# A change to a kernel

A Trainium2 kernel in raw Bass for eight cores. Each change is traced through the code before it is run; then its result is given, and at the end why.

## The inputs

From the reference program:

~~~python
kernel_name = 'mk_recurrent_d1_jaxref_2048_bf96e6'
def setup_inputs(seed: int = 0):
    np.random.seed(seed)
    _w = jnp.asarray
    def _L0_attn_setup():
        import jax, jax.numpy as jnp
        import numpy as np
        NUM_HEADS = 16
        ROPE_BASE = 10000.0
        def build_rope_cache(seq_len, n_elem):
            theta = 1.0 / ROPE_BASE ** (jnp.arange(0, n_elem, 2, dtype=jnp.float32) / n_elem)
            idx_theta = jnp.outer(jnp.arange(seq_len, dtype=jnp.float32), theta)
            return jnp.stack([jnp.cos(idx_theta), jnp.sin(idx_theta)], axis=-1)
        def apply_rope(x, rope):
            B, H, T, D = x.shape
            xt = x.transpose(0, 2, 1, 3)
            xs = xt.reshape(B, T, H, D // 2, 2)
            rc = rope[:T].reshape(1, T, 1, D // 2, 2)
            cos, sin = (rc[..., 0], rc[..., 1])
            x0, x1 = (xs[..., 0], xs[..., 1])
            out = jnp.stack([x0 * cos - x1 * sin, x1 * cos + x0 * sin], axis=-1)
            return out.reshape(B, T, H, D).transpose(0, 2, 1, 3)
        key = jax.random.key(seed)
        k1, k2, k3 = jax.random.split(key, 3)
        B, T, C = (2, 2048, 2048)
        x = jax.random.normal(k1, (B, T, C), dtype=jnp.float32)
        w_atten = jax.random.normal(k2, (3 * C, C), dtype=jnp.float32) * (1.0 / np.sqrt(C))
        w_proj = jax.random.normal(k3, (C, C), dtype=jnp.float32) * (1.0 / np.sqrt(C))
        return {'x': x, 'w_atten': w_atten, 'w_proj': w_proj}
    _L0_attn_in = _L0_attn_setup()
    def _L0_ffn_setup():
        import jax, jax.numpy as jnp
        import numpy as np
        def _sparsify_2to4(h):
            B, S, I = h.shape
            g = h.reshape(B, S, I // 4, 4)
            a = jnp.abs(g)
            _, idx = jax.lax.top_k(a, 2)
            pos = jnp.arange(4)
            mask = (pos == idx[..., 0:1]) | (pos == idx[..., 1:2])
            return (g * mask.astype(g.dtype)).reshape(B, S, I)
        key = jax.random.key(seed)
        k1, k2, k3, k4 = jax.random.split(key, 4)
        B, S, H, I = (4, 2048, 2048, 8192)
        x = jax.random.normal(k1, (B, S, H), dtype=jnp.float32)
        w_gate = jax.random.normal(k2, (H, I), dtype=jnp.float32) / np.sqrt(H)
        w_up = jax.random.normal(k3, (H, I), dtype=jnp.float32) / np.sqrt(H)
        w_down = jax.random.normal(k4, (I, H), dtype=jnp.float32) / np.sqrt(I)
        return {'x': x, 'w_gate': w_gate, 'w_up': w_up, 'w_down': w_down}
    _L0_ffn_in = _L0_ffn_setup()
    _d = {
        "L0_attn_x": _L0_attn_in["x"],
        "L0_attn_w_atten": _L0_attn_in["w_atten"],
        "L0_attn_w_proj": _L0_attn_in["w_proj"],
        "L0_ffn_w_gate": _L0_ffn_in["w_gate"],
        "L0_ffn_w_up": _L0_ffn_in["w_up"],
        "L0_ffn_w_down": _L0_ffn_in["w_down"],
    }
    _x0 = _d["L0_attn_x"]
    _d["L0_attn_x"] = jax.random.normal(jax.random.fold_in(jax.random.key(seed), 1), (4, 2048, 2048), dtype=_x0.dtype)
    del _x0
    return _d
~~~

## The kernel

This version passes the check below. Parts that the changes do not touch are left out, as marked.

~~~python
import numpy as np
import ml_dtypes
from contextlib import ExitStack
import concourse.bass as bass
import concourse.mybir as mybir
from concourse.bass_utils import run_bass_kernel_spmd
F32 = mybir.dt.float32
BF16 = mybir.dt.bfloat16
ALU = mybir.AluOpType
AF = mybir.ActivationFunctionType
B, T, C, H, D, I = 4, 2048, 2048, 16, 128, 8192
NF = C // 128
NT = T // 512
OWN = T // 2
NG = 8
NIP = I // 256
NIC = I // 128
EXP_BIAS = -2.0
EXP_SCALE = float(1.0 / np.sqrt(128.0))
LN_EPS = 1e-5
class Arena:
    def __init__(self, ap, cols):
        self.ap = ap
        self.cols = cols
        self.ptr = 0
        self.marks = []
    def alloc(self, f32cols, dtype=F32):
        f32cols = int(f32cols)
        a = self.ptr
        assert a + f32cols <= self.cols, f"arena overflow {a}+{f32cols}>{self.cols}"
        self.ptr = a + f32cols
        v = self.ap[:, a:a + f32cols]
        if dtype == BF16:
            v = v.bitcast(BF16)
        return v
    def mark(self):
        self.marks.append(self.ptr)
    def release(self):
        self.ptr = self.marks.pop()
SEMS = [
# ... lines 41 to 46 left out
    "dG0", "dG1", "dG2", "dG3", "v_gc", "p_gu", "a_si", "v_h", "a_hq", "v_hb", "v_ch", "p_tp",
    "v_te", "dHT0", "dHT1",
    "dHTB", "dWD0", "dWD1", "dWD2", "v_wd", "p_dn", "a_g", "dSI0", "dSI1", "dXI0", "dXI1",
    "v_c1", "v_c2", "dOUT0", "dOUT1",
]
def att_tiles():
    out = []
    had = {}
    for blk in range(4 * NG):
        a = blk % 2
        keys = list(range(0, 4 * a + 4)) + list(range(8, 8 + 4 * a + 4))
        for qi, qpos in enumerate(keys):
            slot = qi % 3
            out.append((blk, qi, len(keys), qpos, slot, had.get(slot)))
            had[slot] = len(out) - 1
    return out
def build_nc():
    nc = bass.Bass("TRN2", target_bir_lowering=False)
    xT = nc.dram_tensor("xT", [C, T], F32, kind="ExternalInput").ap()
    wqT = nc.dram_tensor("wqT", [C, C], F32, kind="ExternalInput").ap()
    wkT = nc.dram_tensor("wkT", [C, C], F32, kind="ExternalInput").ap()
    wvT = nc.dram_tensor("wvT", [C, C], F32, kind="ExternalInput").ap()
    wpT = nc.dram_tensor("wpT", [C, C], F32, kind="ExternalInput").ap()
    wgu = nc.dram_tensor("wgu", [C, 2 * I], F32, kind="ExternalInput").ap()
    wd = nc.dram_tensor("wd", [I, C], F32, kind="ExternalInput").ap()
    ropeC = nc.dram_tensor("ropeC", [128, T], F32, kind="ExternalInput").ap()
    ropeS = nc.dram_tensor("ropeS", [128, T], F32, kind="ExternalInput").ap()
    pmat = nc.dram_tensor("pmat", [128, 128], BF16, kind="ExternalInput").ap()
    ident = nc.dram_tensor("ident", [128, 128], BF16, kind="ExternalInput").ap()
    masks = nc.dram_tensor("masks", [128, 9 * 512], BF16, kind="ExternalInput").ap()
    out = nc.dram_tensor("out", [C, OWN], F32, kind="ExternalOutput").ap()
    d_y = nc.dram_tensor("d_y", [C, OWN], BF16).ap()
    d_s = nc.dram_tensor("d_s", [C, OWN], F32).ap()
    d_hT = nc.dram_tensor("d_hT", [128, NIC * OWN], BF16).ap()
    st = ExitStack()
    ARENA_COLS = 49088
    arena_t = st.enter_context(nc.sbuf_tensor("arena", [128, ARENA_COLS], F32))
    A = Arena(arena_t.ap(), ARENA_COLS)
    rcos = A.alloc(T // 2, BF16)
    rsin = A.alloc(T // 2, BF16)
    pm_sb = A.alloc(64, BF16)
    id_sb = A.alloc(64, BF16)
    mk_sb = A.alloc(9 * 256, BF16)
    ones_colb = A.alloc(1, BF16)
    ones_rowf = A.alloc(128)
    consts = A.alloc(2)
    A.mark()
    xn = A.alloc(NF * T // 2, BF16)
    xnv = xn[:].rearrange("p (c x) -> p c x", x=T)
    nc.const_aps.register(F32, EXP_BIAS, consts[:, 0:1])
    nc.const_aps.register(F32, LN_EPS, consts[:, 1:2])
    ps = [st.enter_context(nc.psum_tensor(f"ps{i}", [128, 512], F32)).ap()
# ... lines 99 to 113 left out
    xfv = [v[:].rearrange("p (c x) -> p c x", x=512) for v in x_f32]
# ... lines 115 to 141 left out
    A.mark()
    gstag2 = [A.alloc(NF * 128) for _ in range(4)]
    wgu_bf = [A.alloc(NF * 256, BF16) for _ in range(2)]
    sg2 = [A.alloc(256), A.alloc(256)]
    h_sb = A.alloc(8 * 512)
    hsq3 = [A.alloc(512) for _ in range(3)]
    hbf3 = [A.alloc(256, BF16) for _ in range(3)]
    thi = A.alloc(256)
    tlo = A.alloc(256)
    tu1 = A.alloc(128)
    tu2 = A.alloc(128)
    tm2 = A.alloc(128)
    tge = A.alloc(512)
    hsp3 = [A.alloc(256, BF16) for _ in range(3)]
    tpev2 = [A.alloc(256, BF16) for _ in range(2)]
    hv = h_sb[:].rearrange("p (t x) -> p t x", x=512)
    A.release()
    A.release()
    A.mark()
    hT_sb = A.alloc(NIC * 256, BF16)
    wd_st = [A.alloc(NIC * 64) for _ in range(3)]
    wd_b = [A.alloc(NIC * 64, BF16) for _ in range(2)]
    g2 = [A.alloc(512) for _ in range(2)]
    s_in = [A.alloc(512) for _ in range(2)]
    x_in = [A.alloc(512) for _ in range(2)]
    o_sb = [A.alloc(512) for _ in range(2)]
    hTv = hT_sb[:].rearrange("p (c x) -> p c x", x=512)
    A.release()
    S = {name: st.enter_context(nc.semaphore(name)) for name in SEMS}
    UNITS = [("k", h2, tile) for h2 in range(2) for tile in range(NT)] + \
            [("q", h2, tile) for h2 in range(2) for tile in range(2)]
    TILES = att_tiles()
    SBANK = [0, 1, 4]
    wgv = [w[:].rearrange("p (c d) -> p c d", d=512) for w in wgu_bf]
    wdbv = [w[:].rearrange("p (c d) -> p c d", d=128) for w in wd_b]
    def gu_bank_before(n):
        tc = n % 8
        return n - 6 if tc >= 6 else n - 2 if tc < 2 else n - 8
    def prog_sync(e):
# ... lines 181 to 185 left out
        for tt in range(NT):
# ... lines 187 to 212 left out
        for cs4 in range(4):
# ... lines 214 to 216 left out
            e.dma_start(out=wstag3[:].rearrange("p (c d) -> p c d", d=512),
                        in_=src).then_inc(S["dWP0" if cs4 % 2 == 0 else "dWP1"], 16)
        for ip in range(NIP):
            for qt in range(4):
                if ip == 0 and qt == 0:
                    e.wait_ge(S["p_pj"], 32)
                    e.wait_ge(S["a_se"], 32)
                    e.wait_ge(S["v_wp"], 4)
                if ip >= 1:
                    e.wait_ge(S["v_gc"], 4 * (ip - 1) + qt + 1)
                srcw = wgu[:, ip * 512 + qt * 128:ip * 512 + (qt + 1) * 128] \
                    .rearrange("(c p) d -> p c d", p=128)
                e.dma_start(out=gstag2[qt][:].rearrange("p (c d) -> p c d", d=128),
                            in_=srcw).then_inc(S[f"dG{qt}"], 16)
        for sweep in range(2):
            if sweep == 0:
                e.wait_ge(S["dHT0"], 16 * 64)
                e.wait_ge(S["dHT1"], 16 * 64)
                e.wait_ge(S["v_ch"], 7 * 128)
                e.wait_ge(S["v_h"], 256)
                e.wait_ge(S["v_te"], 128)
                e.wait_ge(S["p_gu"], 256)
            else:
                e.wait_ge(S["p_dn"], 16)
            e.dma_start(out=hTv, in_=d_hT[:].rearrange("p (c x) -> p c x", x=OWN)
                        [:, :, sweep * 512:(sweep + 1) * 512]).then_inc(S["dHTB"], 16)
            for fc in range(NF):
                for hf in range(2):
                    n = 2 * (NF * sweep + fc) + hf
                    if n >= 3:
                        e.wait_ge(S["v_wd"], n - 2)
                    srcw = wd[hf * (I // 2):(hf + 1) * (I // 2),
                              fc * 128:(fc + 1) * 128].rearrange("(c p) d -> p c d", p=128)
                    e.dma_start(out=wd_st[n % 3][:].rearrange("p (c d) -> p c d", d=128),
                                in_=srcw).then_inc(S[f"dWD{n % 3}"], 16)
    def prog_tensor(e):
        e.wait_ge(S["v_const"], 4)
        for tt in range(NT):
# ... lines 255 to 277 left out
        def swap(u):
            e.wait_ge(S["a_r"], u + 1)
            if u:
                e.wait_ge(S["v_m2"], u)
            e.matmul(ps[6][:], pm_sb[:], kraw2[u % 2][:], start=True, stop=True).then_inc(S["p_sw"])
# ... lines 283 to 304 left out
        for g in range(NG):
            for ui, (kind, h2, tile) in enumerate(UNITS):
# ... lines 307 to 313 left out
                for f in range(NF):
                    mm = e.matmul(ps[4 + ui % 2][:], w[:, f, h2 * 128:(h2 + 1) * 128],
                                  xnv[:, f, tile * 512:(tile + 1) * 512],
                                  start=(f == 0), stop=(f == NF - 1))
                mm.then_inc(S["p_u"])
                if ui >= 1:
                    swap(u - 1)
            swap(12 * g + 11)
            e.wait_ge(S["v_wc"], 3 * g + 2)
            for tc in range(16):
# ... lines 324 to 327 left out
                for f in range(NF):
                    mm = e.matmul(ps[4 + tc % 2][:, 0:256], xnv[:, f, tc * 128:(tc + 1) * 128],
                                  wvv[:, f, :], start=(f == 0), stop=(f == NF - 1))
                mm.then_inc(S["p_v"])
            e.wait_ge(S["v_ro"], 12 * (g + 1))
            e.wait_ge(S["a_ve"], 16 * (g + 1))
# ... lines 334 to 353 left out
        for k in range(32):
# ... lines 355 to 363 left out
            for yc in range(NF):
                mm = e.matmul(ps[k % 4][:], wpv[:, yc, cc * 128:(cc + 1) * 128],
                              yav[:, yc, tt2 * 512:(tt2 + 1) * 512],
                              start=(yc == 0), stop=(yc == NF - 1))
            mm.then_inc(S["p_pj"])
        def transposes(c):
            e.wait_ge(S["v_ch"], 7 * c + 7)
            if c >= 2:
                e.wait_ge(S["v_te"], c - 1)
            for icl in range(4):
                mm = e.transpose(ps[6 + c % 2][:].bitcast(BF16)[:, icl * 128:(icl + 1) * 128],
                                 hsp3[c % 3][:, icl * 128:(icl + 1) * 128], id_sb[:])
            mm.then_inc(S["p_tp"])
        for n in range(8 * NIP):
            ip, tc = n // 8, n % 8
            if tc == 0:
                e.wait_ge(S["v_gc"], 4 * (ip + 1))
            if n < 8:
                e.wait_ge(S["a_se"], 32)
            if gu_bank_before(n) >= 0:
                e.wait_ge(S["v_h"], gu_bank_before(n) + 1)
            for f in range(NF):
                mm = e.matmul(ps[tc % 6][:], xnv[:, f, tc * 128:(tc + 1) * 128],
                              wgv[ip % 2][:, f, :], start=(f == 0), stop=(f == NF - 1))
            mm.then_inc(S["p_gu"])
            s = 8 * (ip // 2) + tc
            if ip % 2 == 1 and s >= 3:
                transposes(s - 3)
        for c in range(125, 128):
            transposes(c)
        for k in range(2 * NF):
            if k % NF == 0:
                e.wait_ge(S["dHTB"], 16 * (k // NF + 1))
            e.wait_ge(S["v_wd"], 2 * k + 2)
            if k >= 2:
                e.wait_ge(S["a_g"], k - 1)
            for ic in range(NIC):
                mm = e.matmul(ps[k % 2][:], wdbv[k % 2][:, ic, :], hTv[:, ic, :],
                              start=(ic == 0), stop=(ic == NIC - 1))
            mm.then_inc(S["p_dn"])
    def prog_scalar(e):
        e.wait_ge(S["v_const"], 4)
        for tt in range(NT):
# ... lines 407 to 440 left out
        for k in range(32):
            e.wait_ge(S["p_pj"], k + 1)
            if k:
                e.wait_ge(S["dS"], 16 * k)
            e.copy(s_stage[:], ps[k % 4][:]).then_inc(S["a_se"])
        e.wait_ge(S["dS"], 16 * 32)
        for n in range(8 * NIP):
            ip, tc = n // 8, n % 8
            e.wait_ge(S["p_gu"], n + 1)
            if n >= 2:
                e.wait_ge(S["v_h"], n - 1)
            e.activation(sg2[tc % 2][:], ps[tc % 6][:, 0:256], AF.Silu).then_inc(S["a_si"])
            if ip % 2 == 1:
                s = 8 * (ip // 2) + tc
                e.wait_ge(S["v_h"], n + 1)
                if s >= 3:
                    e.wait_ge(S["v_ch"], 7 * (s - 3) + 6)
                e.activation(hsq3[s % 3][:], hv[:, tc, :], AF.Square).then_inc(S["a_hq"])
        e.wait_ge(S["p_tp"], 128)
        for k in range(2 * NF):
            e.wait_ge(S["p_dn"], k + 1)
            if k >= 2:
                e.wait_ge(S["v_c1"], k - 1)
            e.activation(g2[k % 2][:], ps[k % 2][:], AF.Silu).then_inc(S["a_g"])
    def prog_vector(e):
# ... lines 466 to 473 left out
        for tt in range(NT):
# ... lines 475 to 509 left out
            e.tensor_tensor(xnv[:, :, tt * 512:(tt + 1) * 512], xfv[tt % 2], rb3,
                            ALU.mult).then_inc(S["v_xn"])
        def rope(u):
            kind, h2, tile = UNITS[u % 12]
            g = u // 12
            e.wait_ge(S["a_r"], u + 1)
            if u:
                e.wait_ge(S["v_ro"], u)
            e.tensor_tensor(rt1[:], kraw2[u % 2][:], rcos[:, tile * 512:(tile + 1) * 512],
                            ALU.mult).then_inc(S["v_m1"])
            e.wait_ge(S["p_sw"], u + 1)
            e.tensor_tensor(rt2[:], ps[6][:], rsin[:, tile * 512:(tile + 1) * 512],
                            ALU.mult).then_inc(S["v_m2"])
            if kind == "k":
                dst = kh[:, h2 * T + tile * 512:h2 * T + (tile + 1) * 512]
            else:
                dst = qh[:, h2 * OWN + tile * 512:h2 * OWN + (tile + 1) * 512]
            e.wait_ge(S["v_m1"], u + 1)
            e.wait_ge(S["v_m2"], u + 1)
            if g:
                e.wait_ge(S["p_rp"], 4 * g)
            e.tensor_tensor(dst, rt1[:], rt2[:], ALU.add).then_inc(S["v_ro"])
# ... lines 532 to 555 left out
        for cs4 in range(4):
# ... lines 557 to 560 left out
            else:
                e.wait_ge(S["p_pj"], 8 * (cs4 - 1))
            e.tensor_copy(wp_bf[cs4 % 2][:], wstag3[:]).then_inc(S["v_wp"])
        def cast_gu(ip):
            for qt in range(4):
                e.wait_ge(S[f"dG{qt}"], 16 * (ip + 1))
                if qt == 0 and ip < 2:
                    e.wait_ge(S["a_se"], 32)
                    e.wait_ge(S["dS"], 16 * 32)
                elif qt == 0:
                    e.wait_ge(S["p_gu"], 8 * (ip - 1))
                e.tensor_copy(wgv[ip % 2][:, :, qt * 128:(qt + 1) * 128],
                              gstag2[qt][:].rearrange("p (c d) -> p c d", d=128)).then_inc(S["v_gc"])
        def sparsify(c):
            hsq = hsq3[c % 3]
            q4 = hsq[:].rearrange("p (g x) -> p g x", x=4)
            q2 = hsq[:].rearrange("p (g x) -> p g x", x=2)
            hi2 = thi[:].rearrange("p (g x) -> p g x", x=2)
            lo2 = tlo[:].rearrange("p (g x) -> p g x", x=2)
            e.wait_ge(S["a_hq"], c + 1)
            if c:
                e.wait_ge(S["v_ch"], 7 * c)
            e.tensor_tensor(thi[:], q2[:, :, 0], q2[:, :, 1], ALU.max).then_inc(S["v_ch"])
            e.tensor_tensor(tlo[:], q2[:, :, 0], q2[:, :, 1], ALU.min).then_inc(S["v_ch"])
            e.wait_ge(S["v_ch"], 7 * c + 1)
            e.tensor_tensor(tu1[:], hi2[:, :, 0], hi2[:, :, 1], ALU.min).then_inc(S["v_ch"])
            e.wait_ge(S["v_ch"], 7 * c + 2)
            e.tensor_tensor(tu2[:], lo2[:, :, 0], lo2[:, :, 1], ALU.max).then_inc(S["v_ch"])
            e.wait_ge(S["v_ch"], 7 * c + 4)
            e.tensor_tensor(tm2[:], tu1[:], tu2[:], ALU.max).then_inc(S["v_ch"])
            m2b = tm2[:].unsqueeze(2).broadcast_to((128, 128, 4))
            e.wait_ge(S["v_ch"], 7 * c + 5)
            e.tensor_tensor(tge[:].rearrange("p (g x) -> p g x", x=4), q4, m2b,
                            ALU.is_ge).then_inc(S["v_ch"])
            e.wait_ge(S["v_ch"], 7 * c + 6)
            if c >= 3:
                e.wait_ge(S["p_tp"], c - 2)
            e.tensor_tensor(hsp3[c % 3][:], hbf3[c % 3][:], tge[:], ALU.mult).then_inc(S["v_ch"])
        def evacuate(c):
            e.wait_ge(S["p_tp"], c + 1)
            if c >= 2:
                e.wait_ge(S[f"dHT{c % 2}"], 16 * (c // 2))
            e.tensor_copy(tpev2[c % 2][:], ps[6 + c % 2][:].bitcast(BF16)[:, 0:512]).then_inc(S["v_te"])
        cast_gu(0)
        cast_gu(1)
        for n in range(8 * NIP):
            ip, tc = n // 8, n % 8
            s = 8 * (ip // 2) + tc
            e.wait_ge(S["a_si"], n + 1)
            if ip >= 2:
                e.wait_ge(S["a_hq"], 8 * (ip // 2 - 1) + tc + 1)
                e.wait_ge(S["v_hb"], 8 * (ip // 2 - 1) + tc + 1)
            half = hv[:, tc, (ip % 2) * 256:(ip % 2 + 1) * 256]
            e.tensor_tensor(half, sg2[tc % 2][:], ps[tc % 6][:, 256:512], ALU.mult).then_inc(S["v_h"])
            if ip % 2 == 1:
                e.wait_ge(S["v_h"], n + 1)
                if s >= 3:
                    e.wait_ge(S["v_ch"], 7 * (s - 2))
                e.tensor_copy(hbf3[s % 3][:], hv[:, tc, :]).then_inc(S["v_hb"])
                if s >= 2:
                    sparsify(s - 2)
                if s >= 3:
                    evacuate(s - 3)
            if tc == 7 and ip + 2 < NIP:
                cast_gu(ip + 2)
        sparsify(126)
        sparsify(127)
        evacuate(125)
        evacuate(126)
        evacuate(127)
        def cast_down(k):
            for hf in range(2):
                n = 2 * k + hf
                e.wait_ge(S[f"dWD{n % 3}"], 16 * (n // 3 + 1))
                if k >= 2:
                    e.wait_ge(S["p_dn"], k - 1)
                e.tensor_copy(wdbv[k % 2][:, hf * (NIC // 2):(hf + 1) * (NIC // 2), :],
                              wd_st[n % 3][:].rearrange("p (c d) -> p c d", d=128)).then_inc(S["v_wd"])
        for k in range(2 * NF):
            cast_down(k)
# ... lines 641 to 643 left out
            if k >= 2:
                e.wait_ge(S[f"dOUT{b}"], 16 * (k // 2))
            e.tensor_tensor(o_sb[b], s_in[b], g2[b][:], ALU.mult).then_inc(S["v_c1"])
            e.wait_ge(S["v_c1"], k + 1)
            e.wait_ge(S[f"dXI{b}"], 16 * (k // 2 + 1))
            e.tensor_tensor(o_sb[b], o_sb[b], x_in[b], ALU.add).then_inc(S["v_c2"])
        e.wait_ge(S["dOUT0"], 16 * NF)
        e.wait_ge(S["dOUT1"], 16 * NF)
    def prog_gpsimd(e):
        for blk in range(4 * NG):
            head, a = blk // 2, blk % 2
            e.wait_ge(S["v_y"], blk + 1)
            e.dma_start(out=d_y[head * 128:(head + 1) * 128, a * 512:(a + 1) * 512],
                        in_=y_sb[:]).then_inc(S["dY"], 16)
        for k in range(32):
            c_chunk, tt2 = k // 2, k % 2
            e.wait_ge(S["a_se"], k + 1)
            e.dma_start(out=d_s[c_chunk * 128:(c_chunk + 1) * 128, tt2 * 512:(tt2 + 1) * 512],
                        in_=s_stage[:]).then_inc(S["dS"], 16)
        d_hTv = d_hT[:].rearrange("p (c x) -> p c x", x=OWN)
        for c in range(128):
            ipg2, tc = c // 8, c % 8
            e.wait_ge(S["v_te"], c + 1)
            e.dma_start(out=d_hTv[:, ipg2 * 4:(ipg2 + 1) * 4, tc * 128:(tc + 1) * 128],
                        in_=tpev2[c % 2][:].rearrange("p (c x) -> p c x", x=128)
                        ).then_inc(S[f"dHT{c % 2}"], 16)
        e.wait_ge(S["p_gu"], 256)
        e.wait_ge(S["v_ch"], 7 * 128)
        for k in range(2 * NF):
            sweep, fc, b = k // NF, k % NF, k % 2
            rows = slice(fc * 128, (fc + 1) * 128)
            cols = slice(sweep * 512, (sweep + 1) * 512)
            if k >= 2:
                e.wait_ge(S[f"dOUT{b}"], 16 * (k // 2))
            e.dma_start(out=s_in[b], in_=d_s[rows, cols]).then_inc(S[f"dSI{b}"], 16)
            e.dma_start(out=x_in[b], in_=xT[rows, cols]).then_inc(S[f"dXI{b}"], 16)
            e.wait_ge(S["v_c2"], k + 1)
            e.dma_start(out=out[rows, cols], in_=o_sb[b]).then_inc(S[f"dOUT{b}"], 16)
# ... lines 682 to 689 left out
def _host_stage(x_full, w_atten, w_proj, w_gate, w_up, w_down):
# ... lines 691 to 697 left out
    wgu = np.empty((C, 2 * I), dtype=np.float32)
    for ip in range(NIP):
        wgu[:, ip * 512:ip * 512 + 256] = w_gate[:, ip * 256:(ip + 1) * 256]
        wgu[:, ip * 512 + 256:(ip + 1) * 512] = w_up[:, ip * 256:(ip + 1) * 256]
# ... lines 702 to 708 left out
    for core in range(8):
# ... lines 710 to 734 left out
        in_maps.append({
            "xT": xTc,
            "wqT": wqT, "wkT": wkT, "wvT": wvT, "wpT": wpT,
            "wgu": wgu, "wd": np.ascontiguousarray(w_down),
# ... lines 739 to 762 left out
~~~

## The check

Each version is built for the chip and then run in the instruction-level simulator with its race detector on. The run must end, and the outputs must be finite and agree with the reference within bounds. A version can fail by a data race, a semaphore race, a deadlock, NaN or inf, wrong values, a read of memory that it has not written, or a refusal by the build. The simulator fills memory that was never written with NaN and refuses most reads of bytes that still belong to an earlier tile.

## Change 1, to the kernel above

~~~diff
--- before.py
+++ after.py
@@ -13,8 +13,10 @@
 NT = T // 512
 OWN = T // 2
 NG = 8
-NIP = I // 256
+NGB = I // 512
 NIC = I // 128
+NGU = 8 * NGB
+NPIECE = NGU + 64
 EXP_BIAS = -2.0
 EXP_SCALE = float(1.0 / np.sqrt(128.0))
 LN_EPS = 1e-5
@@ -44,10 +46,10 @@
     "dW0", "dW1", "dW2", "v_wc", "p_u", "a_r", "p_sw", "v_m1", "v_m2", "v_ro", "p_v", "a_ve",
     "p_s", "a_e", "p_den", "p_pv", "v_rcp", "p_rp", "a_rpe", "v_y", "dY",
     "dYB", "dWP0", "dWP1", "v_wp", "p_pj", "a_se", "dS",
-    "dG0", "dG1", "dG2", "dG3", "v_gc", "p_gu", "a_si", "v_h", "a_hq", "v_hb", "v_ch", "p_tp",
-    "v_te", "dHT0", "dHT1",
-    "dHTB", "dWD0", "dWD1", "dWD2", "v_wd", "p_dn", "a_g", "dSI0", "dSI1", "dXI0", "dXI1",
-    "v_c1", "v_c2", "dOUT0", "dOUT1",
+    "dWS0", "dWS1", "dWS2", "a_wc", "p_gt", "p_up", "a_si", "v_h", "a_hq", "a_hb", "v_ch",
+    "dSP0", "dSP1", "dHR0", "dHR1", "dHR2", "dHR3",
+    "p_dp", "p_dg", "a_g", "dSI0", "dSI1", "dXI0", "dXI1",
+    "v_c1", "v_c2", "dOUT0", "dOUT1", "dOUT2", "dOUT3",
 ]
 def att_tiles():
     out = []
@@ -67,8 +69,8 @@
     wkT = nc.dram_tensor("wkT", [C, C], F32, kind="ExternalInput").ap()
     wvT = nc.dram_tensor("wvT", [C, C], F32, kind="ExternalInput").ap()
     wpT = nc.dram_tensor("wpT", [C, C], F32, kind="ExternalInput").ap()
-    wgu = nc.dram_tensor("wgu", [C, 2 * I], F32, kind="ExternalInput").ap()
-    wd = nc.dram_tensor("wd", [I, C], F32, kind="ExternalInput").ap()
+    wgu = nc.dram_tensor("wgu", [NGU, 128, 2048], F32, kind="ExternalInput").ap()
+    wd = nc.dram_tensor("wd", [64, 128, 2048], F32, kind="ExternalInput").ap()
     ropeC = nc.dram_tensor("ropeC", [128, T], F32, kind="ExternalInput").ap()
     ropeS = nc.dram_tensor("ropeS", [128, T], F32, kind="ExternalInput").ap()
     pmat = nc.dram_tensor("pmat", [128, 128], BF16, kind="ExternalInput").ap()
@@ -77,22 +79,23 @@
     out = nc.dram_tensor("out", [C, OWN], F32, kind="ExternalOutput").ap()
     d_y = nc.dram_tensor("d_y", [C, OWN], BF16).ap()
     d_s = nc.dram_tensor("d_s", [C, OWN], F32).ap()
-    d_hT = nc.dram_tensor("d_hT", [128, NIC * OWN], BF16).ap()
+    d_hT = nc.dram_tensor("d_hT", [128, 32 * OWN], BF16).ap()
     st = ExitStack()
     ARENA_COLS = 49088
     arena_t = st.enter_context(nc.sbuf_tensor("arena", [128, ARENA_COLS], F32))
     A = Arena(arena_t.ap(), ARENA_COLS)
+    ones_colb = A.alloc(1, BF16)
+    ones_rowf = A.alloc(128)
+    consts = A.alloc(2)
+    A.ptr = 256
+    xn_h = [A.alloc(NF * OWN // 2, BF16) for _ in range(2)]
+    RING = 256 + NF * OWN // 2
     rcos = A.alloc(T // 2, BF16)
     rsin = A.alloc(T // 2, BF16)
     pm_sb = A.alloc(64, BF16)
     id_sb = A.alloc(64, BF16)
     mk_sb = A.alloc(9 * 256, BF16)
-    ones_colb = A.alloc(1, BF16)
-    ones_rowf = A.alloc(128)
-    consts = A.alloc(2)
-    A.mark()
-    xn = A.alloc(NF * T // 2, BF16)
-    xnv = xn[:].rearrange("p (c x) -> p c x", x=T)
+    xnv = [v[:].rearrange("p (c x) -> p c x", x=OWN) for v in xn_h]
     nc.const_aps.register(F32, EXP_BIAS, consts[:, 0:1])
     nc.const_aps.register(F32, LN_EPS, consts[:, 1:2])
     ps = [st.enter_context(nc.psum_tensor(f"ps{i}", [128, 512], F32)).ap()
@@ -139,44 +142,44 @@
     s_stage = A.alloc(512)
     yav = y_all[:].rearrange("p (c x) -> p c x", x=OWN)
     A.release()
-    A.mark()
-    gstag2 = [A.alloc(NF * 128) for _ in range(4)]
-    wgu_bf = [A.alloc(NF * 256, BF16) for _ in range(2)]
-    sg2 = [A.alloc(256), A.alloc(256)]
-    h_sb = A.alloc(8 * 512)
-    hsq3 = [A.alloc(512) for _ in range(3)]
-    hbf3 = [A.alloc(256, BF16) for _ in range(3)]
-    thi = A.alloc(256)
-    tlo = A.alloc(256)
-    tu1 = A.alloc(128)
-    tu2 = A.alloc(128)
-    tm2 = A.alloc(128)
-    tge = A.alloc(512)
-    hsp3 = [A.alloc(256, BF16) for _ in range(3)]
-    tpev2 = [A.alloc(256, BF16) for _ in range(2)]
-    hv = h_sb[:].rearrange("p (t x) -> p t x", x=512)
-    A.release()
-    A.release()
-    A.mark()
-    hT_sb = A.alloc(NIC * 256, BF16)
-    wd_st = [A.alloc(NIC * 64) for _ in range(3)]
-    wd_b = [A.alloc(NIC * 64, BF16) for _ in range(2)]
-    g2 = [A.alloc(512) for _ in range(2)]
+    A.ptr = RING
+    wst = [A.alloc(2048) for _ in range(3)]
+    wbf = [A.alloc(1024, BF16) for _ in range(5)]
+    hT = [A.alloc(512, BF16) for _ in range(32)]
+    WORK = A.ptr
+    q_sb = [A.alloc(4 * 512) for _ in range(2)]
+    hbf = [A.alloc(4 * 256, BF16) for _ in range(2)]
+    hi = A.alloc(2 * 512)
+    lo = A.alloc(2 * 512)
+    h_sb = [A.alloc(512) for _ in range(2)]
+    sg = [A.alloc(512) for _ in range(2)]
+    hspill = [A.alloc(4 * 256, BF16) for _ in range(2)]
+    qv = [v[:].rearrange("p (r x) -> p r x", x=512) for v in q_sb]
+    hbv = [v[:].rearrange("p (r x) -> p r x", x=512) for v in hbf]
+    hiv = hi[:].rearrange("p (r x) -> p r x", x=512)
+    lov = lo[:].rearrange("p (r x) -> p r x", x=512)
+    mkv = lo[:].bitcast(BF16).rearrange("p (r x) -> p r x", x=512)
+    hspv = [v[:].rearrange("p (r x) -> p r x", x=512) for v in hspill]
+    hT_lo = A.ap[:, RING + 3 * 2048 + 5 * 1024:WORK].bitcast(BF16).rearrange("p (c x) -> p c x", x=OWN)
+    A.ptr = 256
+    hT += [A.alloc(512, BF16) for _ in range(16)]
+    A.ptr = WORK
+    hT += [A.alloc(512, BF16) for _ in range(16)]
+    hT_mid = A.ap[:, 256:256 + 16 * 512].bitcast(BF16)
+    hT_hi = A.ap[:, WORK:WORK + 16 * 512].bitcast(BF16)
+    g4 = [A.alloc(512) for _ in range(4)]
     s_in = [A.alloc(512) for _ in range(2)]
     x_in = [A.alloc(512) for _ in range(2)]
-    o_sb = [A.alloc(512) for _ in range(2)]
-    hTv = hT_sb[:].rearrange("p (c x) -> p c x", x=512)
-    A.release()
     S = {name: st.enter_context(nc.semaphore(name)) for name in SEMS}
     UNITS = [("k", h2, tile) for h2 in range(2) for tile in range(NT)] + \
             [("q", h2, tile) for h2 in range(2) for tile in range(2)]
     TILES = att_tiles()
     SBANK = [0, 1, 4]
-    wgv = [w[:].rearrange("p (c d) -> p c d", d=512) for w in wgu_bf]
-    wdbv = [w[:].rearrange("p (c d) -> p c d", d=128) for w in wd_b]
-    def gu_bank_before(n):
-        tc = n % 8
-        return n - 6 if tc >= 6 else n - 2 if tc < 2 else n - 8
+    def wait_piece_free(e, n):
+        if n < NGU:
+            e.wait_ge(S["p_up"], 2 * (n // 2) + 2)
+        else:
+            e.wait_ge(S["p_dp"], n - NGU + 1)
     def prog_sync(e):
         e.dma_start(out=cst32[:, 0:T], in_=ropeC[:]).then_inc(S["dRC"], 16)
         e.dma_start(out=cst32[:, T:2 * T], in_=ropeS[:]).then_inc(S["dRS"], 16)
@@ -216,39 +219,12 @@
             src = wpT[:, cs4 * 512:(cs4 + 1) * 512].rearrange("(c p) d -> p c d", p=128)
             e.dma_start(out=wstag3[:].rearrange("p (c d) -> p c d", d=512),
                         in_=src).then_inc(S["dWP0" if cs4 % 2 == 0 else "dWP1"], 16)
-        for ip in range(NIP):
-            for qt in range(4):
-                if ip == 0 and qt == 0:
-                    e.wait_ge(S["p_pj"], 32)
-                    e.wait_ge(S["a_se"], 32)
-                    e.wait_ge(S["v_wp"], 4)
-                if ip >= 1:
-                    e.wait_ge(S["v_gc"], 4 * (ip - 1) + qt + 1)
-                srcw = wgu[:, ip * 512 + qt * 128:ip * 512 + (qt + 1) * 128] \
-                    .rearrange("(c p) d -> p c d", p=128)
-                e.dma_start(out=gstag2[qt][:].rearrange("p (c d) -> p c d", d=128),
-                            in_=srcw).then_inc(S[f"dG{qt}"], 16)
-        for sweep in range(2):
-            if sweep == 0:
-                e.wait_ge(S["dHT0"], 16 * 64)
-                e.wait_ge(S["dHT1"], 16 * 64)
-                e.wait_ge(S["v_ch"], 7 * 128)
-                e.wait_ge(S["v_h"], 256)
-                e.wait_ge(S["v_te"], 128)
-                e.wait_ge(S["p_gu"], 256)
-            else:
-                e.wait_ge(S["p_dn"], 16)
-            e.dma_start(out=hTv, in_=d_hT[:].rearrange("p (c x) -> p c x", x=OWN)
-                        [:, :, sweep * 512:(sweep + 1) * 512]).then_inc(S["dHTB"], 16)
-            for fc in range(NF):
-                for hf in range(2):
-                    n = 2 * (NF * sweep + fc) + hf
-                    if n >= 3:
-                        e.wait_ge(S["v_wd"], n - 2)
-                    srcw = wd[hf * (I // 2):(hf + 1) * (I // 2),
-                              fc * 128:(fc + 1) * 128].rearrange("(c p) d -> p c d", p=128)
-                    e.dma_start(out=wd_st[n % 3][:].rearrange("p (c d) -> p c d", d=128),
-                                in_=srcw).then_inc(S[f"dWD{n % 3}"], 16)
+        e.wait_ge(S["v_ro"], 96)
+        for n in range(NPIECE):
+            if n >= 3:
+                e.wait_ge(S["a_wc"], n - 2)
+            src = wgu[n] if n < NGU else wd[n - NGU]
+            e.dma_start(out=wst[n % 3][:], in_=src).then_inc(S[f"dWS{n % 3}"], 16)
     def prog_tensor(e):
         e.wait_ge(S["v_const"], 4)
         for tt in range(NT):
@@ -313,7 +289,7 @@
                 w = wkv if kind == "k" else wqv
                 for f in range(NF):
                     mm = e.matmul(ps[4 + ui % 2][:], w[:, f, h2 * 128:(h2 + 1) * 128],
-                                  xnv[:, f, tile * 512:(tile + 1) * 512],
+                                  xnv[tile // 2][:, f, (tile % 2) * 512:(tile % 2 + 1) * 512],
                                   start=(f == 0), stop=(f == NF - 1))
                 mm.then_inc(S["p_u"])
                 if ui >= 1:
@@ -326,7 +302,8 @@
                 else:
                     e.wait_ge(S["a_ve"], 16 * g + tc - 1)
                 for f in range(NF):
-                    mm = e.matmul(ps[4 + tc % 2][:, 0:256], xnv[:, f, tc * 128:(tc + 1) * 128],
+                    mm = e.matmul(ps[4 + tc % 2][:, 0:256],
+                                  xnv[tc // 8][:, f, (tc % 8) * 128:(tc % 8 + 1) * 128],
                                   wvv[:, f, :], start=(f == 0), stop=(f == NF - 1))
                 mm.then_inc(S["p_v"])
             e.wait_ge(S["v_ro"], 12 * (g + 1))
@@ -366,42 +343,52 @@
                               yav[:, yc, tt2 * 512:(tt2 + 1) * 512],
                               start=(yc == 0), stop=(yc == NF - 1))
             mm.then_inc(S["p_pj"])
-        def transposes(c):
-            e.wait_ge(S["v_ch"], 7 * c + 7)
-            if c >= 2:
-                e.wait_ge(S["v_te"], c - 1)
-            for icl in range(4):
-                mm = e.transpose(ps[6 + c % 2][:].bitcast(BF16)[:, icl * 128:(icl + 1) * 128],
-                                 hsp3[c % 3][:, icl * 128:(icl + 1) * 128], id_sb[:])
-            mm.then_inc(S["p_tp"])
-        for n in range(8 * NIP):
-            ip, tc = n // 8, n % 8
-            if tc == 0:
-                e.wait_ge(S["v_gc"], 4 * (ip + 1))
-            if n < 8:
-                e.wait_ge(S["a_se"], 32)
-            if gu_bank_before(n) >= 0:
-                e.wait_ge(S["v_h"], gu_bank_before(n) + 1)
-            for f in range(NF):
-                mm = e.matmul(ps[tc % 6][:], xnv[:, f, tc * 128:(tc + 1) * 128],
-                              wgv[ip % 2][:, f, :], start=(f == 0), stop=(f == NF - 1))
-            mm.then_inc(S["p_gu"])
-            s = 8 * (ip // 2) + tc
-            if ip % 2 == 1 and s >= 3:
-                transposes(s - 3)
-        for c in range(125, 128):
-            transposes(c)
-        for k in range(2 * NF):
-            if k % NF == 0:
-                e.wait_ge(S["dHTB"], 16 * (k // NF + 1))
-            e.wait_ge(S["v_wd"], 2 * k + 2)
-            if k >= 2:
-                e.wait_ge(S["a_g"], k - 1)
-            for ic in range(NIC):
-                mm = e.matmul(ps[k % 2][:], wdbv[k % 2][:, ic, :], hTv[:, ic, :],
-                              start=(ic == 0), stop=(ic == NIC - 1))
-            mm.then_inc(S["p_dn"])
+        for m in range(2 * 4 * NGB):
+            half, p = m % 2, m % 3
+            for up in range(2):
+                n = 2 * (m // 2) + up
+                e.wait_ge(S["a_wc"], n + 1)
+                if m >= 3:
+                    e.wait_ge(S["v_h" if up else "a_si"], m - 2)
+                else:
+                    e.wait_ge(S["a_se"], 32)
+                w = wbf[n % 5][:].rearrange("p (c d) -> p c d", d=128)
+                for f in range(NF):
+                    mm = e.matmul(ps[2 * p + up][:], w[:, f, :],
+                                  xnv[0][:, f, half * 512:(half + 1) * 512],
+                                  start=(f == 0), stop=(f == NF - 1))
+                mm.then_inc(S["p_up" if up else "p_gt"])
+        for n in range(64):
+            fg, q = n // 16, n % 16
+            e.wait_ge(S["a_wc"], NGU + n + 1)
+            if n == 0:
+                e.wait_ge(S["v_ch"], 7 * 16)
+            if fg == 0 and q >= 8 and q % 2 == 0:
+                e.wait_ge(S[f"dHR{(q - 8) // 2}"], 16)
+            w = wbf[(NGU + n) % 5][:].rearrange("p (c d) -> p c d", d=512)
+            for bank in range(8):
+                i, half = bank // 2, bank % 2
+                if n == 0:
+                    e.wait_ge(S["a_si"], 128)
+                    e.wait_ge(S["v_h"], 128)
+                elif q == 0:
+                    e.wait_ge(S["a_g"], 8 * (fg - 1) + bank + 1)
+                for j in range(4):
+                    mm = e.matmul(ps[bank][:], w[:, j, i * 128:(i + 1) * 128],
+                                  hT[4 * q + j][:, half * 512:(half + 1) * 512],
+                                  start=(q == 0 and j == 0), stop=(q == 15 and j == 3))
+                if q == 15:
+                    mm.then_inc(S["p_dg"])
+                elif bank == 7:
+                    mm.then_inc(S["p_dp"])
+            if q == 15:
+                e.nop().then_inc(S["p_dp"])
     def prog_scalar(e):
+        def cast_piece(n):
+            e.wait_ge(S[f"dWS{n % 3}"], 16 * (n // 3 + 1))
+            if n >= 5:
+                wait_piece_free(e, n - 5)
+            e.copy(wbf[n % 5][:], wst[n % 3][:]).then_inc(S["a_wc"])
         e.wait_ge(S["v_const"], 4)
         for tt in range(NT):
             e.wait_ge(S["v_cb"], tt + 1)
@@ -443,25 +430,32 @@
             if k:
                 e.wait_ge(S["dS"], 16 * k)
             e.copy(s_stage[:], ps[k % 4][:]).then_inc(S["a_se"])
+            if k == 27:
+                for n in range(3):
+                    cast_piece(n)
         e.wait_ge(S["dS"], 16 * 32)
-        for n in range(8 * NIP):
-            ip, tc = n // 8, n % 8
-            e.wait_ge(S["p_gu"], n + 1)
-            if n >= 2:
-                e.wait_ge(S["v_h"], n - 1)
-            e.activation(sg2[tc % 2][:], ps[tc % 6][:, 0:256], AF.Silu).then_inc(S["a_si"])
-            if ip % 2 == 1:
-                s = 8 * (ip // 2) + tc
-                e.wait_ge(S["v_h"], n + 1)
-                if s >= 3:
-                    e.wait_ge(S["v_ch"], 7 * (s - 3) + 6)
-                e.activation(hsq3[s % 3][:], hv[:, tc, :], AF.Square).then_inc(S["a_hq"])
-        e.wait_ge(S["p_tp"], 128)
-        for k in range(2 * NF):
-            e.wait_ge(S["p_dn"], k + 1)
-            if k >= 2:
-                e.wait_ge(S["v_c1"], k - 1)
-            e.activation(g2[k % 2][:], ps[k % 2][:], AF.Silu).then_inc(S["a_g"])
+        for m in range(2 * 4 * NGB):
+            gb, r, half = m // 8, (m // 2) % 4, m % 2
+            e.wait_ge(S["p_gt"], m + 1)
+            if m >= 2:
+                e.wait_ge(S["v_h"], m - 1)
+            e.activation(sg[m % 2][:], ps[2 * (m % 3)][:], AF.Silu).then_inc(S["a_si"])
+            e.wait_ge(S["v_h"], m + 1)
+            if gb:
+                e.wait_ge(S["v_ch"], 7 * (2 * (gb - 1) + half) + 7)
+            e.activation(qv[half][:, r, :], h_sb[m % 2][:], AF.Square).then_inc(S["a_hq"])
+            e.copy(hbv[half][:, r, :], h_sb[m % 2][:]).then_inc(S["a_hb"])
+            cast_piece(m + 3)
+        e.wait_ge(S["v_ch"], 7 * 2 * NGB)
+        for n in range(64):
+            if NGU + n + 3 < NPIECE:
+                cast_piece(NGU + n + 3)
+            if n % 16 == 15:
+                for k in range(8 * (n // 16), 8 * (n // 16) + 8):
+                    e.wait_ge(S["p_dg"], k + 1)
+                    if k >= 4:
+                        e.wait_ge(S[f"dOUT{k % 4}"], 16 * (k // 4))
+                    e.activation(g4[k % 4][:], ps[k % 8][:], AF.Silu).then_inc(S["a_g"])
     def prog_vector(e):
         e.wait_ge(S["dRC"], 16)
         e.tensor_copy(rcos[:], cst32[:, 0:T]).then_inc(S["v_rc"])
@@ -507,7 +501,7 @@
             e.wait_ge(S["v_sub"], tt + 1)
             e.wait_ge(S["v_rbc"], tt + 1)
             rb3 = rbc[:].unsqueeze(1).broadcast_to((128, NF, 512))
-            e.tensor_tensor(xnv[:, :, tt * 512:(tt + 1) * 512], xfv[tt % 2], rb3,
+            e.tensor_tensor(xnv[tt // 2][:, :, (tt % 2) * 512:(tt % 2 + 1) * 512], xfv[tt % 2], rb3,
                             ALU.mult).then_inc(S["v_xn"])
         def rope(u):
             kind, h2, tile = UNITS[u % 12]
@@ -561,94 +555,55 @@
             else:
                 e.wait_ge(S["p_pj"], 8 * (cs4 - 1))
             e.tensor_copy(wp_bf[cs4 % 2][:], wstag3[:]).then_inc(S["v_wp"])
-        def cast_gu(ip):
-            for qt in range(4):
-                e.wait_ge(S[f"dG{qt}"], 16 * (ip + 1))
-                if qt == 0 and ip < 2:
-                    e.wait_ge(S["a_se"], 32)
-                    e.wait_ge(S["dS"], 16 * 32)
-                elif qt == 0:
-                    e.wait_ge(S["p_gu"], 8 * (ip - 1))
-                e.tensor_copy(wgv[ip % 2][:, :, qt * 128:(qt + 1) * 128],
-                              gstag2[qt][:].rearrange("p (c d) -> p c d", d=128)).then_inc(S["v_gc"])
-        def sparsify(c):
-            hsq = hsq3[c % 3]
-            q4 = hsq[:].rearrange("p (g x) -> p g x", x=4)
-            q2 = hsq[:].rearrange("p (g x) -> p g x", x=2)
-            hi2 = thi[:].rearrange("p (g x) -> p g x", x=2)
-            lo2 = tlo[:].rearrange("p (g x) -> p g x", x=2)
-            e.wait_ge(S["a_hq"], c + 1)
+        def sparsify(gb, half):
+            c = 7 * (2 * gb + half)
+            e.wait_ge(S["a_hb"], 8 * gb + 6 + half + 1)
             if c:
-                e.wait_ge(S["v_ch"], 7 * c)
-            e.tensor_tensor(thi[:], q2[:, :, 0], q2[:, :, 1], ALU.max).then_inc(S["v_ch"])
-            e.tensor_tensor(tlo[:], q2[:, :, 0], q2[:, :, 1], ALU.min).then_inc(S["v_ch"])
-            e.wait_ge(S["v_ch"], 7 * c + 1)
-            e.tensor_tensor(tu1[:], hi2[:, :, 0], hi2[:, :, 1], ALU.min).then_inc(S["v_ch"])
-            e.wait_ge(S["v_ch"], 7 * c + 2)
-            e.tensor_tensor(tu2[:], lo2[:, :, 0], lo2[:, :, 1], ALU.max).then_inc(S["v_ch"])
-            e.wait_ge(S["v_ch"], 7 * c + 4)
-            e.tensor_tensor(tm2[:], tu1[:], tu2[:], ALU.max).then_inc(S["v_ch"])
-            m2b = tm2[:].unsqueeze(2).broadcast_to((128, 128, 4))
-            e.wait_ge(S["v_ch"], 7 * c + 5)
-            e.tensor_tensor(tge[:].rearrange("p (g x) -> p g x", x=4), q4, m2b,
-                            ALU.is_ge).then_inc(S["v_ch"])
-            e.wait_ge(S["v_ch"], 7 * c + 6)
-            if c >= 3:
-                e.wait_ge(S["p_tp"], c - 2)
-            e.tensor_tensor(hsp3[c % 3][:], hbf3[c % 3][:], tge[:], ALU.mult).then_inc(S["v_ch"])
-        def evacuate(c):
-            e.wait_ge(S["p_tp"], c + 1)
-            if c >= 2:
-                e.wait_ge(S[f"dHT{c % 2}"], 16 * (c // 2))
-            e.tensor_copy(tpev2[c % 2][:], ps[6 + c % 2][:].bitcast(BF16)[:, 0:512]).then_inc(S["v_te"])
-        cast_gu(0)
-        cast_gu(1)
-        for n in range(8 * NIP):
-            ip, tc = n // 8, n % 8
-            s = 8 * (ip // 2) + tc
-            e.wait_ge(S["a_si"], n + 1)
-            if ip >= 2:
-                e.wait_ge(S["a_hq"], 8 * (ip // 2 - 1) + tc + 1)
-                e.wait_ge(S["v_hb"], 8 * (ip // 2 - 1) + tc + 1)
-            half = hv[:, tc, (ip % 2) * 256:(ip % 2 + 1) * 256]
-            e.tensor_tensor(half, sg2[tc % 2][:], ps[tc % 6][:, 256:512], ALU.mult).then_inc(S["v_h"])
-            if ip % 2 == 1:
-                e.wait_ge(S["v_h"], n + 1)
-                if s >= 3:
-                    e.wait_ge(S["v_ch"], 7 * (s - 2))
-                e.tensor_copy(hbf3[s % 3][:], hv[:, tc, :]).then_inc(S["v_hb"])
-                if s >= 2:
-                    sparsify(s - 2)
-                if s >= 3:
-                    evacuate(s - 3)
-            if tc == 7 and ip + 2 < NIP:
-                cast_gu(ip + 2)
-        sparsify(126)
-        sparsify(127)
-        evacuate(125)
-        evacuate(126)
-        evacuate(127)
-        def cast_down(k):
-            for hf in range(2):
-                n = 2 * k + hf
-                e.wait_ge(S[f"dWD{n % 3}"], 16 * (n // 3 + 1))
-                if k >= 2:
-                    e.wait_ge(S["p_dn"], k - 1)
-                e.tensor_copy(wdbv[k % 2][:, hf * (NIC // 2):(hf + 1) * (NIC // 2), :],
-                              wd_st[n % 3][:].rearrange("p (c d) -> p c d", d=128)).then_inc(S["v_wd"])
+                e.wait_ge(S["v_ch"], c)
+            e.tensor_tensor(hiv, qv[half][:, 0:2, :], qv[half][:, 2:4, :], ALU.max).then_inc(S["v_ch"])
+            e.tensor_tensor(lov, qv[half][:, 0:2, :], qv[half][:, 2:4, :], ALU.min).then_inc(S["v_ch"])
+            e.wait_ge(S["v_ch"], c + 1)
+            e.tensor_tensor(hiv[:, 0, :], hiv[:, 0, :], hiv[:, 1, :], ALU.min).then_inc(S["v_ch"])
+            e.wait_ge(S["v_ch"], c + 2)
+            e.tensor_tensor(lov[:, 0, :], lov[:, 0, :], lov[:, 1, :], ALU.max).then_inc(S["v_ch"])
+            e.wait_ge(S["v_ch"], c + 4)
+            e.tensor_tensor(hiv[:, 0, :], hiv[:, 0, :], lov[:, 0, :], ALU.max).then_inc(S["v_ch"])
+            e.wait_ge(S["v_ch"], c + 5)
+            m2 = hiv[:, 0, :].unsqueeze(1).broadcast_to((128, 4, 512))
+            e.tensor_tensor(mkv, qv[half], m2, ALU.is_ge).then_inc(S["v_ch"])
+            e.wait_ge(S["v_ch"], c + 6)
+            if gb < 8:
+                dst = hT_lo[:, 4 * gb:4 * gb + 4, half * 512:(half + 1) * 512]
+            else:
+                w = 2 * (gb - 8) + half
+                if w >= 2:
+                    e.wait_ge(S[f"dSP{w % 2}"], 16 * (w // 2))
+                dst = hspv[w % 2]
+            e.tensor_tensor(dst, hbv[half], mkv, ALU.mult).then_inc(S["v_ch"])
+        e.wait_ge(S["dS"], 16 * 32)
+        e.wait_ge(S["a_se"], 32)
+        for m in range(2 * 4 * NGB):
+            e.wait_ge(S["a_si"], m + 1)
+            e.wait_ge(S["p_up"], m + 1)
+            if m >= 2:
+                e.wait_ge(S["a_hb"], m - 1)
+                e.wait_ge(S["a_hq"], m - 1)
+            e.tensor_tensor(h_sb[m % 2][:], sg[m % 2][:], ps[2 * (m % 3) + 1][:], ALU.mult).then_inc(S["v_h"])
+            if m % 8 == 7:
+                sparsify(m // 8, 0)
+            if m % 8 == 0 and m:
+                sparsify(m // 8 - 1, 1)
+        sparsify(NGB - 1, 1)
         for k in range(2 * NF):
-            cast_down(k)
             b = k % 2
             e.wait_ge(S["a_g"], k + 1)
             e.wait_ge(S[f"dSI{b}"], 16 * (k // 2 + 1))
-            if k >= 2:
-                e.wait_ge(S[f"dOUT{b}"], 16 * (k // 2))
-            e.tensor_tensor(o_sb[b], s_in[b], g2[b][:], ALU.mult).then_inc(S["v_c1"])
+            e.tensor_tensor(g4[k % 4][:], g4[k % 4][:], s_in[b][:], ALU.mult).then_inc(S["v_c1"])
             e.wait_ge(S["v_c1"], k + 1)
             e.wait_ge(S[f"dXI{b}"], 16 * (k // 2 + 1))
-            e.tensor_tensor(o_sb[b], o_sb[b], x_in[b], ALU.add).then_inc(S["v_c2"])
-        e.wait_ge(S["dOUT0"], 16 * NF)
-        e.wait_ge(S["dOUT1"], 16 * NF)
+            e.tensor_tensor(g4[k % 4][:], g4[k % 4][:], x_in[b][:], ALU.add).then_inc(S["v_c2"])
+        for j in range(4):
+            e.wait_ge(S[f"dOUT{j}"], 16 * 8)
     def prog_gpsimd(e):
         for blk in range(4 * NG):
             head, a = blk // 2, blk % 2
@@ -661,24 +616,35 @@
             e.dma_start(out=d_s[c_chunk * 128:(c_chunk + 1) * 128, tt2 * 512:(tt2 + 1) * 512],
                         in_=s_stage[:]).then_inc(S["dS"], 16)
         d_hTv = d_hT[:].rearrange("p (c x) -> p c x", x=OWN)
-        for c in range(128):
-            ipg2, tc = c // 8, c % 8
-            e.wait_ge(S["v_te"], c + 1)
-            e.dma_start(out=d_hTv[:, ipg2 * 4:(ipg2 + 1) * 4, tc * 128:(tc + 1) * 128],
-                        in_=tpev2[c % 2][:].rearrange("p (c x) -> p c x", x=128)
-                        ).then_inc(S[f"dHT{c % 2}"], 16)
-        e.wait_ge(S["p_gu"], 256)
-        e.wait_ge(S["v_ch"], 7 * 128)
-        for k in range(2 * NF):
-            sweep, fc, b = k // NF, k % NF, k % 2
+        for w in range(16):
+            gb, half = 8 + w // 2, w % 2
+            e.wait_ge(S["v_ch"], 7 * (2 * gb + half) + 7)
+            e.dma_start(out=d_hTv[:, 4 * (gb - 8):4 * (gb - 8) + 4, half * 512:(half + 1) * 512],
+                        in_=hspv[w % 2]).then_inc(S[f"dSP{w % 2}"], 16)
+        e.wait_ge(S["p_up"], 128)
+        for i in range(4):
+            e.wait_ge(S["dSP0"], 16 * (2 * i + 2))
+            e.wait_ge(S["dSP1"], 16 * (2 * i + 2))
+            dst = hT_mid if i < 2 else hT_hi
+            e.dma_start(out=dst[:, (i % 2) * 8 * OWN:(i % 2 + 1) * 8 * OWN],
+                        in_=d_hT[:, i * 8 * OWN:(i + 1) * 8 * OWN]).then_inc(S[f"dHR{i}"], 16)
+        def load_sx(k):
+            fc, half, b = 4 * (k // 8) + (k % 8) // 2, k % 2, k % 2
             rows = slice(fc * 128, (fc + 1) * 128)
-            cols = slice(sweep * 512, (sweep + 1) * 512)
+            cols = slice(half * 512, (half + 1) * 512)
             if k >= 2:
-                e.wait_ge(S[f"dOUT{b}"], 16 * (k // 2))
+                e.wait_ge(S["v_c2"], k - 1)
             e.dma_start(out=s_in[b], in_=d_s[rows, cols]).then_inc(S[f"dSI{b}"], 16)
             e.dma_start(out=x_in[b], in_=xT[rows, cols]).then_inc(S[f"dXI{b}"], 16)
+        load_sx(0)
+        load_sx(1)
+        for k in range(2 * NF):
+            fc, half = 4 * (k // 8) + (k % 8) // 2, k % 2
             e.wait_ge(S["v_c2"], k + 1)
-            e.dma_start(out=out[rows, cols], in_=o_sb[b]).then_inc(S[f"dOUT{b}"], 16)
+            e.dma_start(out=out[fc * 128:(fc + 1) * 128, half * 512:(half + 1) * 512],
+                        in_=g4[k % 4][:]).then_inc(S[f"dOUT{k % 4}"], 16)
+            if k + 2 < 2 * NF:
+                load_sx(k + 2)
     with nc.Block() as block:
         block.sync(prog_sync)
         block.tensor(prog_tensor)
@@ -695,10 +661,10 @@
     wkT = np.ascontiguousarray(wk.T)
     wvT = np.ascontiguousarray(wv.T)
     wpT = np.ascontiguousarray(w_proj.T)
-    wgu = np.empty((C, 2 * I), dtype=np.float32)
-    for ip in range(NIP):
-        wgu[:, ip * 512:ip * 512 + 256] = w_gate[:, ip * 256:(ip + 1) * 256]
-        wgu[:, ip * 512 + 256:(ip + 1) * 512] = w_up[:, ip * 256:(ip + 1) * 256]
+    wg6 = np.stack([w_gate, w_up]).reshape(2, NF, 128, NGB, 128, 4)
+    wgu = np.ascontiguousarray(wg6.transpose(3, 5, 0, 2, 1, 4)).reshape(NGU, 128, 2048)
+    wd5 = w_down.reshape(NGB, 128, 4, 4, 512)
+    wdp = np.ascontiguousarray(wd5.transpose(3, 0, 1, 2, 4)).reshape(64, 128, 2048)
     pm = np.zeros((128, 128), dtype=ml_dtypes.bfloat16)
     for i in range(64):
         pm[2 * i + 1, 2 * i] = -1.0
@@ -735,7 +701,7 @@
         in_maps.append({
             "xT": xTc,
             "wqT": wqT, "wkT": wkT, "wvT": wvT, "wpT": wpT,
-            "wgu": wgu, "wd": np.ascontiguousarray(w_down),
+            "wgu": wgu, "wd": wdp,
             "ropeC": ropeCc, "ropeS": ropeSc,
             "pmat": pm, "ident": ident,
             "masks": mk.astype(ml_dtypes.bfloat16),
~~~

### Trace

1. Hunks in order.
- Constants: `NGB`=16, `NGU`=128, `NPIECE`=192.
- `SEMS`: adds `dWS*`, `a_wc`, `p_gt`, `p_up`, `a_hb`, `dSP*`, `dHR*`, `p_dp`, `p_dg`, `dOUT2/3`.
- DRAM: `wgu` [128,128,2048], `wd` [64,128,2048], `d_hT` 32 chunks.
- Arena head: `xn_h` two halves from column 256, `RING`=8448.
- FFN arena: `wst`, `wbf`, `hT`, work buffers, `hT_mid`, `hT_hi`, `g4`; `wait_piece_free`.
- Sync: one weight stream into `wst[n%3]`.
- Tensor: `xnv` indexing; gate/up in banks 0-5; down in banks 0-7; a `nop` increment.
- Scalar: `cast_piece`, Silu, Square, copy.
- Vector: `xnv` write, new `sparsify`, epilogue in `g4`.
- GpSimd: spill, reload, `load_sx`.
- Host: weight repacking.

2. Arena columns (fp32).
- `xn_h[0]` 256..8448, `xn_h[1]` 8448..16640, `rcos` to 17664, `rsin` to 18688, `pm_sb`/`id_sb` to 18816, `mk_sb` to 21120.
- `wst` 8448..14592, `wbf` 14592..19712, `hT_lo` 19712..36096 = `WORK`.
- `q_sb` 36096..40192 (`q_sb[0]` to 38144), `hbf` to 42240, `hi` to 43264, `lo` to 44288, `h_sb` to 45312, `sg` to 46336, `hspill` to 48384, under 49088.
- Down phase: `hT_mid` 256..8448, `hT_hi` 36096..44288, `g4` 44288..46336, `s_in` to 47360, `x_in` to 48384.
- So `hT_hi` aliases `q_sb`, `hbf`, `hi`, `lo`; `s_in` and `x_in` alias `hspill`. The attention buffers start about 125 columns later than before; their allocation lines are left out, so that total cannot be formed.

3. First weight DMAs. `wst` overlays `xn_h[1]`. The printed wait is `e.wait_ge(S["v_ro"], 96)`, which covers the last rope but not the V matmuls of group 7 that read `xnv[1]`. The sync waits before the `wpT` loads (lines 214 to 216) are left out, so this stays undecided. The casts at `k == 27` follow `p_pj` ≥ 28, after all attention matmuls, so the overwrite of `rcos` and `xn_h[1]` by `wbf[0..2]` (14592..17664) is ordered behind them.

4. Gate/up progress. Tensor trip m uses pieces `2*(m//2)` and `+1` and waits `a_wc` ≥ n+1. Scalar trip m casts piece m+3 and waits for piece m-2 free.
- m=0: tensor needs pieces 0, 1, cast at k=27.
- m=2: needs piece 3, cast in scalar trip 0. Scalar trip 2 casts piece 5 and waits `p_up` ≥ 2, already true.
- m=64: cast 67, piece 62 needs `p_up` ≥ 64; `v_h` ≥ 65 has already implied `p_up` ≥ 65.
- m=127: cast 130, piece 125 needs `p_up` ≥ 126. Met.
- Banks: the gate bank waits `a_si` ≥ m-2, the up bank `v_h` ≥ m-2, both the readers of trip m-3. Closed.

5. Sparsify against scalar. `sparsify(gb,0)` runs after `v_h` 8gb+8 and needs `a_hb` ≥ 8gb+7 (trip 8gb+6), whose Square precedes the copy on the ScalarE FIFO queue; no `a_hq` wait is written, so that order rests on the later copy alone. Scalar trip 8gb+8 waits `v_ch` ≥ 14gb+7, given by that call. `sparsify(gb,1)` runs after vector trip 8gb+8 and needs `a_hb` ≥ 8gb+8; scalar trip 8gb+9 waits `v_ch` ≥ 14gb+14. No cycle. `v_ch` ends at 7·32 = 224.

6. Does the first down matmul wait for the right count? `e.wait_ge(S["v_ch"], 7 * 16)` = 112 covers gb 0..7, both halves, which is exactly `hT_lo`, chunks 0..31. Chunks 32..63 are guarded by `dHR0..3` at q = 8, 10, 12, 14. Correct.

7. Reload. After the 16 spills GpSimd waits `p_up` ≥ 128, which frees `xn_h[0]` for `hT_mid`. For `hT_hi`, i=2 waits only `dSP` ≥ 96, which looks too small for buffers that the last sparsify reads. The issue of spill w=15 already waited `v_ch` ≥ 224 on the same queue, and that call waited `a_hb` ≥ 128. That line closes it. `dSP{w%2}` has one DMA in flight at a time: vector waits `16*(w//2)` before refilling, and GpSimd issues only after that refill. At i=3 both are waited to 128 before `load_sx(0)` overwrites `hspill`.

8. Down phase progress. Tensor n needs `a_wc` ≥ 129+n. Scalar trip n casts piece 131+n and waits piece 126+n free: for n ≥ 2, `p_dp` ≥ n-1.
- n=15: cast 146 waits `p_dp` ≥ 14, then the Silus wait `p_dg` 1..8.
- Tensor n=16 waits `a_g` ≥ bank+1. Silu k=4 waits `dOUT0` ≥ 16, given by GpSimd after `v_c2` ≥ 1.
- Last cast is piece 191 at n=60. No deadlock.
- Each bank holds one group, `start` at q=0, j=0, 64 matmuls of 512 columns.

9. The added `nop`. For q=15 every bank's last matmul increments `p_dg`, and `p_dp` is raised by `e.nop().then_inc(S["p_dp"])`. For other q the bank-7 matmul carries it. Who waits on the 16th increment? Scalar trip 17 casts piece 148 into `wbf[3]`, with `wait_piece_free(e, 143)`, `p_dp` ≥ 16; piece 143 is down piece 15, read from `wbf[3]`. The Trainium skill, page "PSUM — Partial Sum Buffer", states that a nop runs on the sequencer once earlier instructions are dispatched, so its increment is no completion signal.
- Data side: scalar trip 15 waited `p_dg` ≥ 8, the last matmul of n=15, before trip 17. The write into `wbf[3]` is therefore ordered by that wait.
- Semaphore side: the nop's increment is unordered against the 15th, from the bank-7 matmul of n=14. One n holds 32 matmuls and the same page gives the TensorE queue as 64 deep, so the nop can fire while n=14 is still in flight.
- The wait for the 15th is `p_dp` ≥ 15 (trip 16, piece 147 over piece 142). That trip also follows `p_dg` ≥ 8, so the data is safe, and with knowledge of the waiter's earlier waits both increments... the matmul's is already past. The count remains one fed from two unordered sources.
- The wait `p_dp` ≥ 14 (trip 15, piece 146 into `wbf[1]` over piece 141, n=13) comes before any `p_dg` wait. Tensor n=15 needs only `a_wc` ≥ 144, cast in trip 12. The bank-7 matmul of n=13 lies 64 matmuls before the nop, at the edge of the queue depth. Nothing in the code orders the nop after it, so this wait can be met by the nop or by that matmul.

10. Values. `wg6.transpose(3,5,0,2,1,4)` gives piece 8gb+2r+up with columns i = 512gb+4p+r. `wd5` gives piece 16fg+q, partition p, row 512q+4p+j, matching `hT[4q+j]`. The second largest of four is max(min(hi), max(lo)), valid for the pairing (0,2),(1,3). The output index `4*(k//8)+(k%8)//2` matches bank = 2i+half. The layout agrees.

11. Legality. `mkv` (bf16 view of `lo`) is written after `v_ch` ≥ c+5, when `lov` is dead. Each VectorE op has at most one PSUM input. GpSimd DMAs keep their dtype. The Trainium skill does not say whether the build takes a `nop` with an increment.

12. Weighing. No deadlock, overflow or layout error was found. The `wst` overwrite in step 3 would come earliest but depends on unseen lines. The printed fault is `p_dp`, incremented by matmuls and by a sequencer nop with no order between them, first mattering at scalar trip 15 of the down phase, `p_dp` ≥ 14. It should be reported as a semaphore race, with a data race on `wbf` as the second reading. A pass is possible if the simulator treats the nop as ordered behind the matmuls. The forecast is a semaphore race.

Verdict before the run: it fails with a semaphore race (chance of passing: 36 in 100).

### Result

The version failed with a semaphore race.

~~~text
SemaphoreRace: PE (I-13088) increments semaphore 171:p_dp from 15 to 16 and is not ordered after Activation (I-18022)'s wait for it >= 12, which can be met by PE (I-12953) (incremented it to 12) and also by this update: on hardware the wait may pass after either.
~~~

## Trying a fix

Step 9 of the trace found the fault: `e.nop().then_inc(S["p_dp"])` at n=15 is PE's I-13088, 15 to 16, and nothing orders it after the matmul increment I-12953, to 12. The wait is scalar trip 13's `p_dp` >= 12. A repair must signal piece 15 by matmul completion, which `p_dg` already does.

~~~diff
--- before.py
+++ after.py
@@ -180,5 +180,9 @@
             e.wait_ge(S["p_up"], 2 * (n // 2) + 2)
         else:
-            e.wait_ge(S["p_dp"], n - NGU + 1)
+            fg, q = (n - NGU) // 16, (n - NGU) % 16
+            if q == 15:
+                e.wait_ge(S["p_dg"], 8 * (fg + 1))
+            else:
+                e.wait_ge(S["p_dp"], 15 * fg + q + 1)
     def prog_sync(e):
         e.dma_start(out=cst32[:, 0:T], in_=ropeC[:]).then_inc(S["dRC"], 16)
@@ -382,6 +386,4 @@
                 elif bank == 7:
                     mm.then_inc(S["p_dp"])
-            if q == 15:
-                e.nop().then_inc(S["p_dp"])
     def prog_scalar(e):
         def cast_piece(n):
~~~

Only bank-7 matmuls now raise `p_dp`, in completion order, 15 per group and 60 in all. Piece 15 of a group is freed by `p_dg` >= 8 * (fg + 1), which scalar trip 16 * fg + 15 has already waited for, so trip 16 * fg + 17 cannot deadlock on it. The new risk is the recount: trip 18 needs 16, given by n=16. The epilogue and the values had not been checked to the end, and a hidden fault there is the main doubt. Chance of passing: 86 in 100.

The patched version passed the check.

The run confirms both hunks together; neither was tested alone, and the patched version was not run on a chip. The patch cures the fault: each increment of `p_dp` now comes from a matmul's completion, and piece 15 of a group is freed by `p_dg`, a count that ScalarE has already waited for two trips earlier. No overlap and no part of the change is given up, and the printed lines show no other `nop`.

## Why change 1 failed

The Trainium skill, page "PSUM — Partial Sum Buffer", gives the rule: a nop fires once earlier instructions are dispatched, not completed, while matmuls complete in program order. Before the change `p_dn` was raised by the last matmul of each k, so completion order protected its waits.

Harm on a chip is unsettled and not run. In the first group, the exposed waits that come before the `p_dg` wait are those of trips 13, 14 and 15. They count up to matmuls lying 128, 96 and 64 matmuls ahead of the nop, against a queue the page gives as 64 deep. The message makes no allowance for that depth.

The trace in hindsight. The forecast was right. Step 9 decided it by finding the nop's increment unordered against the matmuls' increments.

Step 12 is false in "first mattering at scalar trip 15 of the down phase, `p_dp` ≥ 14". The first exposed wait is trip 13's, because tensor n=15 waits `a_wc` ≥ 144, raised in trip 12, which orders the nop only behind trip 12's wait for 11.

Step 11's doubt is settled: the build accepts the nop. Step 12's doubt is settled: the checker does not order the nop behind the matmuls.

Step 3 rested on left-out sync lines. The patched version keeps `e.wait_ge(S["v_ro"], 96)`, and also step 5's `a_hb`-only wait, and the simulator reported neither. On a chip both are not run.

To carry over. When a change adds a `nop` to increment a semaphore that matmuls also increment, list every wait on that semaphore that does not count the nop's increment. Each is safe when the waiter's earlier waits already cover the increments that it counts, or when the nop is ordered after the wait, or after the increments that the wait counts, and races when none of these holds. The increment belongs on the producing matmul or on a drain, or the waiter should use the semaphore that matmul already raises.
